# A change to a kernel

A Trainium2 kernel in raw Bass. Each change is traced through the code before it is run; then its result is given, and at the end why.

## The inputs

From the reference program:

~~~python
kernel_name = 'mk_xattn_seq_d1_seqx_r2_5eebc4'
~~~

The reference program's inputs, by name, type and shape:

~~~text
x: float32 [2, 2048, 512]
ctx_768: float32 [2, 77, 384]
mask_BxS2_if1: int32 [2, 77]
L0_xattn_Wq: float32 [512, 4096]
L0_xattn_Wk: float32 [384, 4096]
L0_xattn_Wv: float32 [384, 4096]
L0_xattn_Wo: float32 [4096, 512]
L0_xattn_gamma: float32 [512]
L0_xattn_beta: float32 [512]
~~~

## The kernel

This version passes the check below. Parts that the changes do not touch are left out, as marked.

~~~python
from contextlib import ExitStack
import concourse.bass as bass
from concourse import mybir
F32 = mybir.dt.float32
F32R = mybir.dt.float32r
I32 = mybir.dt.int32
ALU = mybir.AluOpType
ACT = mybir.ActivationFunctionType
AX_X = mybir.AxisListType.X
P = 128
BANK = 512
EPS = 1e-5
# ... lines 13 to 15 left out
STRIP = 32
# ... lines 17 to 23 left out
        self.batches, self.keys = mask.shape
        self.heads = w_proj.shape[0]
        self.dim = w_proj.shape[2] * P
        self.dim_t = self.dim // P
        self.row = self.heads * self.keys
        self.half = self.row // 2
        self.kept = self.keys - 1
        self.kept_toks = self.batches * self.kept
        self.kept_row = self.heads * self.kept
        self.kept_half = self.kept_row // 2
        self.slot = self.keys + self.keys % 2
# ... lines 35 to 44 left out
def build(nc, x_tiles, x_rows, ctx_t, wk, wq_t, wv, wo, mask, gamma, beta, out, turned):
    s = Shapes(x_tiles, ctx_t, wk, wo, mask)
    T, H, USES = s.tiles, s.heads, 2 * s.heads
    W_RING, XT_RING, X_RING, OUT_RING = 3, 2, 3, 3
    FIRST_TURNED, FIRST_ON_X = 3, 2
    CHUNK = 2
    CHUNKS = T // CHUNK
    WARM_UP = 8
    FREE_VW = 3
    FULL_PROJ, FULL_OUT = 3, 2
    RESTS_OF_VECTOR = (USES - 1,)
    STRIPS = P // STRIP
# ... lines 57 to 63 stand in the diff
    T_PARTS = [(n, b) for b in range(s.batches) for n in T_ORDER]
    t_no = {part: n + 1 for n, part in enumerate(T_PARTS)}
    assert CHUNK == 2 and s.per_batch % 2 == 0
    with ExitStack() as stack:
        def sb(name, shape, dt=F32):
            return stack.enter_context(nc.sbuf_tensor(name, shape, dt))
        def sem(name):
            return stack.enter_context(nc.semaphore(name))
        ctx_sb = sb("ctx_sb", [P, s.ctx_t, s.toks])
        with ExitStack() as early:
            ctx_rel = early.enter_context(nc.sbuf_tensor("ctx_rel", [P, s.ctx_t, s.kept_toks], F32))
# ... lines 75 to 81 left out
        mask_low = sb("mask_low", [P, s.toks])
        s1 = sb("s1", [P, s.kept_half])
# ... lines 84 to 86 left out
        with ExitStack() as late:
# ... lines 88 to 98 left out
            x_in = [lt(f"x_in{n}", [P, CHUNK, s.model]) for n in range(X_RING)]
            xo_hi, xo_lo = [xo_hi0, xo_hi1], [xo_lo0, xo_lo1]
        with ExitStack() as raw:
            w_proj_sb = [raw.enter_context(nc.sbuf_tensor(f"w_proj{n}", [P, s.dim_t, s.ctx_t, P], F32))
                         for n in range(W_RING)]
            w_out_sb = [raw.enter_context(nc.sbuf_tensor(f"w_out{n}", [P, s.model_t, s.dim_t, P], F32))
# ... lines 105 to 110 left out
        a_hi = sb("a_hi", [P, s.model_t, s.batches, s.kept_row], F32R)
        sb("gap9", [P, s.model_t * s.batches * s.heads])
        a_lo = sb("a_lo", [P, s.model_t, s.batches, s.kept_row], F32R)
        sb("gap10", [P, s.model_t * s.batches * s.heads])
        w_proj_hi, wo_lo_odd, t_sb = [], [], []
        def vw_and_proj(name, n):
            with ExitStack() as early:
                early.enter_context(nc.sbuf_tensor(f"vw_first{n}", [P, FREE_VW, s.batches, s.model], F32R))
                w_proj_hi.append(early.enter_context(nc.sbuf_tensor(f"w_proj_hi{n}", [P, s.dim_t, s.ctx_t, P], F32R)))
# ... lines 120 to 129 left out
        with ExitStack() as spare:
            first_keys = spare.enter_context(nc.sbuf_tensor("first_keys", [P, s.dim_t, s.toks], F32))
# ... lines 132 to 138 left out
        t_hi, t_lo = [t_hi0, t_hi1], [t_lo0, t_lo1]
        with ExitStack() as early:
            strip_sb = early.enter_context(nc.sbuf_tensor("strip_sb", [P, 2, s.model], F32))
        c12 = sb("c12", [P, s.half])
# ... lines 143 to 145 left out
        neg_max = [sb(f"neg_max{n}", [P, H]) for n in range(2)]
        sums = [sb(f"sums{n}", [P, H]) for n in range(2)]
        inv_sums = sb("inv_sums", [P, H])
        stats = sb("stats", [P, 15])
# ... lines 150 to 163 left out
        c2 = sb("c2", [P, s.row])
        u2_w2 = sb("u2_w2", [P, 2, s.kept_half])
        sb("gap14", [P, 2 * (s.half - s.kept_half)])
        u2, w2 = u2_w2[:, 0, :], u2_w2[:, 1, :]
        prob = [sb("prob0", [P, s.row]), prob1]
# ... lines 169 to 173 left out
        prob_t = sb("prob_t", [P, STRIPS, s.key_t, STRIP])
        centred = [sb(f"centred{n}", [P, s.model]) for n in range(2)]
        out_sb = [sb(f"out_sb{n}", [P, s.model]) for n in range(OUT_RING)]
# ... lines 177 to 184 stand in the diff
        ps_out = pairs[3]
# ... lines 186 to 195 stand in the diff
        ld_second = [sem(f"ld_second{n}") for n in range(s.dim_t)]
        ld_third = [sem(f"ld_third{n}") for n in range(2)]
        ld_w_proj = [sem(f"ld_w_proj{n}") for n in range(W_RING)]
        ld_w_out = [sem(f"ld_w_out{n}") for n in range(W_RING)]
        ld_xt = [sem(f"ld_xt{n}") for n in range(XT_RING)]
        ld_x = [sem(f"ld_x{n}") for n in range(X_RING)]
        ld_rest = sem("ld_rest")
        stored = [sem(f"stored{n}") for n in range(OUT_RING)]
        stored_last = sem("stored_last")
        pe_proj, pe_outp = sem("pe_proj"), sem("pe_outp")
        pe_pt, pe_out = sem("pe_pt"), sem("pe_out")
        pe_last, pe_prod = sem("pe_last"), sem("pe_prod")
# ... lines 208 to 214 stand in the diff
        dve_kv_lo, dve_rest = sem("dve_kv_lo"), sem("dve_rest")
        dve_a_lo, dve_vw_lo = sem("dve_a_lo"), sem("dve_vw_lo")
        dve_max, dve_inv, dve_prob = sem("dve_max"), sem("dve_inv"), sem("dve_prob")
        dve_pt_lo, dve_resid, dve_stats, dve_mv = sem("dve_pt_lo"), sem("dve_resid"), sem("dve_stats"), sem("dve_mv")
        pool_eps, dve_t, dve_t_lo = sem("pool_eps"), sem("dve_t"), sem("dve_t_lo")
        dve_comb, dve_half_max = sem("dve_comb"), sem("dve_half_max")
        dve_rel, dve_first_keys, act_last_key = sem("dve_rel"), sem("dve_first_keys"), sem("act_last_key")
        dve_centred, dve_last = sem("dve_centred"), sem("dve_last")
        pool_const, pool_p_lo = sem("pool_const"), sem("pool_p_lo")
        pool_rstd, pool_out = sem("pool_rstd"), sem("pool_out")
        pool_sum, pool_xo_lo = sem("pool_sum"), sem("pool_xo_lo")
        pool_o_lo, pool_v_rest, pool_turned = sem("pool_o_lo"), sem("pool_v_rest"), sem("pool_turned")
        pool_rest = sem("pool_rest")
        dve_zero, dve_turn, act_turn = sem("dve_zero"), sem("dve_turn"), sem("act_turn")
# ... lines 229 to 235 stand in the diff
            return DMA_INC * (n // ring + 1)
        def toks_of(u):
            return s.kept_toks if u < H else s.toks
        def first(pair, u):
            return pair[:, :, 0:toks_of(u)]
        def second(pair, u):
            return pair[:, :, toks_of(u):2 * toks_of(u)]
# ... lines 243 to 252 left out
        def kept_heads(t):
            return t.rearrange("p (h k) -> p h k", k=s.kept)
        def kept_of(t):
            return t.rearrange("p (h k) -> p h k", k=s.keys)[:, :, 0:s.kept]
        def last_of(t):
            return t.rearrange("p (h k) -> p h k", k=s.keys)[:, :, s.kept]
        def by_batch(ap):
            return ap.rearrange("p m (b k) -> p m b k", b=s.batches)
        def head_cols(t, half, h):
            rows = t[:, 2 * half:2 * half + 2, :, h * s.kept:(h + 1) * s.kept]
            apart = s.kept_row + (place(h, 1) - h) * s.kept
# ... lines 264 to 268 left out
        def block_of(chunk, tile, half):
            cols = slice(half * KT * P, (half + 1) * KT * P)
            return xt_in[chunk % XT_RING][:, tile, cols].rearrange("p (k q) -> p k q", q=P)
        def right(a, b, half, cols):
            return a[:, half * KT:(half + 1) * KT, b, cols * s.kept_half:(cols + 1) * s.kept_half]
        def t_at(t, a, n, b):
            return right(a, b, 0, 1) if n == T3 else t[b][:, n, :, :]
# ... lines 276 to 287 left out
        def values(u, k, low):
            at = low * s.toks + s.rest
# ... lines 290 to 309 left out
        def vw_bank(h):
            return pairs[3][:, 0, 0:s.model] if h == H - 1 else ps_vw
        def strips_moved(count):
            return DMA_INC * (s.batches + 1) * count
        def xo_lo_done(p, n):
            return SPLITS * p + n
# ... lines 316 to 322 stand in the diff
            return nth_product(p, 3 if p == 0 else 4)
        def use_w_out(u):
            return use(u - (W_RING if u % W_RING == 0 else 0), W_RING)
        def use_w_proj(u):
            return use(u - (W_RING if u % W_RING < 2 else 0), W_RING)
        def right_steps(b):
            x, y, z, w = t_sb[2 * b][:, :, :], t_sb[1][:, :, :], sum_z, sum_w
            hi = [[right(a_hi, b, half, cols).bitcast(F32) for cols in range(2)] for half in range(2)]
            lo = [[right(a_lo, b, half, cols).bitcast(F32) for cols in range(2)] for half in range(2)]
            return [(z, hi[0][1], lo[0][1], ALU.add), (w, z, hi[0][0], ALU.subtract), (x, w, lo[0][0], ALU.subtract),
# ... lines 333 to 338 left out
        def steps_of(n):
            at = T_ORDER.index(n)
# ... lines 341 to 356 left out
        def batch_of(p):
            return 2 * p // s.per_batch
# ... lines 359 to 363 left out
        def _(sp):
# ... lines 365 to 381 left out
            def load_w_proj(u):
                src = (wk, wv)[u // H][u % H]
# ... lines 384 to 393 left out
            def load_w_out(u):
                src = (wq_t, wo)[u // H][u % H]
# ... lines 396 to 477 left out
        def _(pe):
# ... lines 479 to 512 left out
            def project(u):
                for m in range(s.dim_t):
# ... lines 515 to 519 left out
                    mm = short_product(ps_proj[half], m % 2, w_proj_hi[u % 2], w_proj_lo[u % W_RING],
# ... lines 521 to 523 left out
            def out_product_full(u):
# ... lines 525 to 528 left out
                for m in range(s.model_t):
# ... lines 530 to 536 left out
                    mm = full_product(first(ps_outp[half], u), w_out_sb[u % W_RING], kv_full[u], m, s.dim_t)
# ... lines 538 to 542 left out
            def out_product(u):
# ... lines 544 to 546 left out
                for m in range(s.model_t):
# ... lines 548 to 552 left out
                    mm = short_product(ps_outp[half], m % 2, w_out_hi[u % 2], w_out_lo[u % W_RING],
# ... lines 554 to 556 left out
            def value_product(u):
# ... lines 558 to 567 left out
                for k in range(s.dim_t):
# ... lines 569 to 575 left out
                    for n, (low, w) in enumerate(passes):
                        mm = pe.matmul(vw_bank(h), values(u, k, low), w[:, k, :], start=(k == 0 and n == 0),
                                       stop=(k == s.dim_t - 1 and n == len(passes) - 1))
                mm.then_inc(pe_outp, 1)
            def value_strips(u):
# ... lines 581 to 587 left out
                for k in range(s.dim_t):
                    for g in range(STRIPS):
                        mm = pe.matmul(ps_strips[g * STRIP:(g + 1) * STRIP, h % 2, :], v_rest[u % 2][:, k, :],
                                       w[:, k, g * P:(g + 1) * P], start=(k == 0), stop=(k == s.dim_t - 1))
                mm.then_inc(pe_outp, 1)
            def product(p, bank, left, right_hi, right_lo, begin=True):
                hi, lo = xo_hi[p % 2], xo_lo[p % 2]
                passes = [(hi, right_hi), (hi, right_lo), (lo, right_hi)]
                for k in range(KT):
                    for n, (xs, r) in enumerate(passes):
                        mm = pe.matmul(bank, xs[:, left, k, :], kept_heads(r[:, k, :]),
                                       start=(begin and k == 0 and n == 0),
                                       stop=(k == KT - 1 and n == len(passes) - 1),
                                       skip_group_check=not begin)
                mm.then_inc(pe_prod, 1)
            def first_product(p):
                b = batch_of(p)
                pe.wait_ge(act_seed, p + 1)
                pe.wait_ge(act_xo_hi, SPLITS * p + 1)
                pe.wait_ge(pool_xo_lo, xo_lo_done(p, 1))
                product(p, kept_a, A11, right(a_hi, b, 0, 0), right(a_lo, b, 0, 0), False)
            def product_s2(p):
# ... lines 610 to 647 stand in the diff
                    pe.wait_ge(dve_pt_lo, i)
                else:
                    pe.wait_ge(dve_vw_lo, 2 * H)
                    pe.wait_ge(act_strip, H // 2)
                for j in range(s.key_t - 1):
                    pe.transpose(ps_pt[:, j // 4, (j % 4) * P:(j % 4 + 1) * P], mains_of(prob[i % 2][:, :])[:, j, :],
                                 identity[:, :])
                j = s.key_t - 1
                mm = pe.transpose(ps_pt[0:s.rest_rows, j // 4, (j % 4) * P:(j % 4 + 1) * P],
                                  prob_rest[i % 2][:, 0:s.rest_rows], identity[:, :])
                mm.then_inc(pe_pt, 1)
            def rows_of(j):
                return P if j < s.key_t - 1 else s.rest_rows
            def out_rows(i):
# ... lines 662 to 670 left out
                for j in range(s.key_t):
                    rows = rows_of(j)
                    if i % s.per_batch == 0 and j == s.key_t - 1:
                        pe.wait_ge(pool_rest, b + 1)
                    for n, (ps, v) in enumerate(passes):
                        mm = pe.matmul(ps_out[:, i % 2, 0:s.model], ps[0:rows, j, :], v[0:rows, j, b, :],
                                       start=(not on_x and j == 0 and n == 0),
                                       stop=(j == s.key_t - 1 and n == len(passes) - 1), skip_group_check=on_x)
                mm.then_inc(pe_out, 1)
            def last_out_rows():
                b = LAST // s.per_batch
                pe.wait_ge(dve_pt_lo, LAST + 1)
                pe.wait_ge(act_x, 1)
                hi, lo = pt_hi[LAST % 2], pt_lo[LAST % 2]
                passes = [(hi, vw_hi), (hi, vw_lo), (lo, vw_hi)]
                for half in range(2):
                    cols = slice(half * COLS, (half + 1) * COLS)
# ... lines 688 to 694 stand in the diff
                pe.matmul(pairs[3][:, 0, 0:s.model], ones[:, 0:P], ones[:, :], start=True, stop=True)
            pe.wait_ge(ld_ctx, DMA_INC)
            project_full(0)
            for u in range(USES):
                if u + 1 < USES and whole(u + 1):
                    project_full(u + 1)
                elif u + 1 < USES:
# ... lines 702 to 721 left out
            product_on_a(1)
# ... lines 723 to 725 left out
            out_rows(0)
            transpose_prob(1)
            for p in range(2, NPAIRS):
# ... lines 729 to 737 stand in the diff
                    product_on_a(p)
                    product_s3(p)
                    product_s4(p)
# ... lines 741 to 743 left out
                if p == NPAIRS - 1:
# ... lines 745 to 752 left out
        def _(act):
            for w, ld, to in ((wk[0], ld_first, w_proj_sb[0]), (wk[1], ld_second, w_proj_sb[1])):
                for m in range(0, s.dim_t, 2):
                    act.dma_start(tile_cols(to, m), tile_cols(w, m)).then_inc(ld[m], DMA_INC)
            act.dma_start(mask_sb[:, :], mask.rearrange("b k -> (b k)").partition_broadcast(P)).then_inc(ld_mask, DMA_INC)
            def round_rel():
                act.wait_ge(dve_rel, 1)
                act.activation(rel_split[:, :, 0:s.kept_toks], ctx_rel[:, :, :], ACT.Copy).then_inc(act_ctx_hi, 1)
            def round_w_proj(u):
# ... lines 762 to 764 left out
                for half in range(2):
                    act.activation(half_cols(w_proj_hi[u % 2], half), half_cols(w_proj_sb[u % W_RING], half),
                                   ACT.Copy).then_inc(act_p_hi, 1)
# ... lines 768 to 774 left out
            def round_kv(u):
                if u >= 2:
                    act.wait_ge(pe_outp, 2 * (u - 1))
                to = first_keys if u == 0 else kv_full[u] if whole_out(u) else kv_split(u)
# ... lines 779 to 783 left out
            def take_out_product(u, half):
                act.wait_ge(pe_outp, 2 * u + half + 1)
                act.activation(head_cols(a_hi, half, u), by_batch(first(ps_outp[half], u)), ACT.Copy).then_inc(act_a_hi, 1)
            def split_vw(h):
# ... lines 788 to 790 left out
                elif h // 2 == FREE_VW:
                    act.wait_ge(dve_t_lo, t_no[T4, 0])
                    act.wait_ge(dve_t, t_done(T2, 1))
# ... lines 794 to 799 left out
            def take_strips(pair):
                act.wait_ge(pe_outp, strips_done(2 * pair + 1))
                if pair > 0:
                    act.wait_ge(ld_rest, strips_moved(pair))
                for g in range(STRIPS):
                    e = act.activation(strip_sb[0:s.rest_toks, :, g * P:(g + 1) * P],
                                       ps_strips[g * STRIP:g * STRIP + s.rest_toks, :, :], ACT.Copy)
                e.then_inc(act_strip, 1)
            def split_rest(b):
                if b == 0:
                    act.wait_ge(ld_rest, strips_moved(H // 2))
                    act.wait_ge(dve_t_lo, len(T_PARTS))
                act.activation(vw_hi[0:s.rest_rows, s.key_t - 1, b, :], rest_rows[0:s.rest_rows, b, :], ACT.Copy)\
                   .then_inc(act_vw_hi, 1)
            def last_keys(p):
                act.wait_ge(dve_mask, 1)
                if p > 0:
                    act.wait_ge(act_exp, 2 * p)
# ... lines 818 to 826 stand in the diff
                    act.wait_ge(dve_t, s.batches * T_STEPS[T4])
                    act.wait_ge(dve_t_lo, t_no[T2, s.batches - 1])
                    act.wait_ge(dve_mask, 1)
                else:
                    act.wait_ge(act_exp_a, p)
                b = batch_of(p)
                low = mask_low[:, b * s.keys:(b + 1) * s.keys].unsqueeze(1).to_broadcast([P, HALF_HEADS, s.keys])
                act.activation(scores_a, low, ACT.Copy, scale=2.0).then_inc(act_seed, 1)
            def exps_first(p):
                i = 2 * p
                act.wait_ge(dve_half_max, p + 1)
                for h in range(H):
                    if h == H // 2:
                        e.then_inc(act_exp_a, 1)
                        if p + 1 < NPAIRS:
                            seed(p + 1)
                        if p == 0:
                            last_keys(0)
                            round_later_sums(1)
                        elif 2 <= p < NPAIRS - 1:
# ... lines 847 to 853 stand in the diff
            def exps_second(p):
                i = 2 * p + 1
# ... lines 856 to 862 stand in the diff
                act.wait_ge(dve_t, t_done(n, b))
                act.activation(t_at(t_hi, a_hi, n, b), t_sum(n, b), ACT.Copy).then_inc(act_t_hi, 1)
            def round_blocks(p):
                c = p
                act.wait_ge(ld_xt[c % XT_RING], use(c, XT_RING))
                if p >= 2:
                    act.wait_ge(pe_prod, PRODUCTS * (p - 1))
                elif p == 1:
# ... lines 871 to 873 left out
                act.activation(xo_hi[p % 2][:, A11:A12 + 1, :, :],
                               xt_in[c % XT_RING][:, 0, :].rearrange("p (b k q) -> p b k q", b=2, q=P),
                               ACT.Copy).then_inc(act_xo_hi, 1)
                act.activation(xo_hi[p % 2][:, A22, :, :], block_of(c, 1, 1), ACT.Copy).then_inc(act_xo_hi, 1)
# ... lines 878 to 880 left out
            def round_first_sums(p):
                act.wait_ge(pool_sum, 4 * p + 2)
                act.activation(xo_hi[p % 2][:, S1:S2 + 1, :, :], x_sum[:, 0:2, :, :], ACT.Copy).then_inc(act_xo_hi, 1)
# ... lines 884 to 894 stand in the diff
                src = prob_t[:, :, :, :].rearrange("p a t q -> p t a q")
                act.activation(pt_blocks.rearrange("p t (a q) -> p t a q", q=STRIP), src, ACT.Copy).then_inc(act_turn, 1)
            def split_pt(i):
# ... lines 898 to 903 left out
                act.activation(pt_hi[i % 2][:, :, :], pt_blocks, ACT.Copy).then_inc(act_pt_hi, 1)
            def scale(i):
# ... lines 906 to 908 left out
                act.activation(c, c, ACT.Copy, scale=rstd[i % 2][:, 0:1]).then_inc(act_scaled, 1)
            def scale_first_half(i):
                c = centred[i % 2][:, 0:COLS]
                act.wait_ge(pool_rstd, i + 1)
                act.wait_ge(dve_centred, i + 1)
                act.activation(c, c, ACT.Copy, scale=rstd[i % 2][:, 0:1]).then_inc(act_scaled, 1)
            def put_x(i):
                c = i // CHUNK
                act.wait_ge(ld_x[c % X_RING], use(c, X_RING))
                act.wait_ge(dve_centred, i - 1)
                act.activation(ps_out[:, i % 2, 0:s.model], x_in[c % X_RING][:, i % CHUNK, :], ACT.Copy).then_inc(act_x_in, 1)
# ... lines 920 to 928 stand in the diff
                if u + 1 < USES:
                    round_kv(u + 1)
                if u == H:
# ... lines 932 to 961 left out
                if (u - H) % 2 == 0:
                    take_strips((u - H) // 2)
                if u == H + 6:
# ... lines 965 to 975 stand in the diff
            round_blocks(2)
# ... lines 977 to 988 stand in the diff
                    split_pt(a - 3)
                if p == 2:
                    split_pt(a - 2)
                    put_x(a - 2)
                if p + 1 < NPAIRS:
# ... lines 994 to 999 left out
                else:
                    scale(a - 4)
                    if p + 1 < NPAIRS:
                        round_first_sums(p + 1)
                if p > 3:
                    put_x(a - 2)
                    split_pt(a - 2)
                exps_first(p)
# ... lines 1008 to 1014 stand in the diff
            split_pt(T - 2)
            last_x()
            scale(T - 4)
            split_pt(T - 1)
            scale(T - 3)
            scale_first_half(T - 2)
            act.wait_ge(dve_last, 3)
            act.dma_start(out[LAST * P:T * P, COLS:s.model], out_sb[LAST % OUT_RING][:, COLS:s.model])\
               .then_inc(stored_last, DMA_INC)
        @block.vector
        def _(dve):
            def relate_ctx():
                dve.wait_ge(ld_ctx, DMA_INC)
                for b in range(s.batches):
                    keys = ctx_sb[:, :, b * s.keys:(b + 1) * s.keys]
                    base = keys[:, :, s.kept:s.keys].to_broadcast([P, s.ctx_t, s.kept])
                    mm = dve.tensor_tensor(ctx_rel[:, :, b * s.kept:(b + 1) * s.kept], keys[:, :, 0:s.kept], base,
                                           ALU.subtract)
                mm.then_inc(dve_rel, 1)
# ... lines 1034 to 1037 left out
            def relate_first_keys():
                for half in range(2):
                    tiles = slice(2 * half, 2 * half + 2)
                    keys = by_batch(first_keys[:, tiles, :])
# ... lines 1042 to 1049 left out
            def split_w_out(u, halves=range(2)):
                to = w_out_lo[u % W_RING] if u < H else values_lo(u)
# ... lines 1052 to 1078 left out
            def take_out_product(u, half):
                pair = ps_outp[half]
# ... lines 1081 to 1099 left out
            def right_sum(b, first, last):
                for k in range(first, last):
                    if k == 0:
                        dve.wait_ge(dve_a_lo, 2 * H)
                    if k == 0 and b > 0:
                        dve.wait_ge(dve_t_lo, t_no[T2, b - 1])
                    elif k == T_STEPS[T2]:
                        dve.wait_ge(dve_t_lo, t_no[T2, b])
                    if b or k:
                        dve.wait_ge(dve_t, b * T_STEPS[T4] + k)
                    to, x, y, op = t_steps[b][k]
                    dve.tensor_tensor(to, x, y, op).then_inc(dve_t, 1)
            def split_t(n, b):
                dve.wait_ge(act_t_hi, t_no[n, b])
# ... lines 1114 to 1138 stand in the diff
                return t.rearrange("p (h k) -> p h k", k=s.keys)
            def max_c11(p):
                a = 2 * p
                dve.wait_ge(pe_prod, c11_done(p))
                if p > 0:
# ... lines 1144 to 1177 stand in the diff
                dve.reciprocal(inv, sums[i % 2][:, :]).then_inc(dve_inv, 1)
                dve.wait_ge(dve_inv, i + 1)
                scales = inv.rearrange("p (j n) -> p j n", n=2).unsqueeze(3)
                if i >= 2 and by_transfer(i - 2):
                    dve.wait_ge(dve_turn, turn_no(i - 2) + 1)
                elif i >= 2:
                    dve.wait_ge(pe_pt, pt_no(i - 2) + 1)
                dve.tensor_tensor(prob_rest[i % 2][:, 0:s.rest_rows].rearrange("p (j n k) -> p j n k", n=2, k=s.rest),
                                  ends_of(prob[i % 2][:, :], H // 2), scales.to_broadcast([P, H // 2, 2, s.rest]), ALU.mult)
                mains = mains_of(prob[i % 2][:, :]).rearrange("p j (n k) -> p j n k", n=2)
                dve.tensor_tensor(mains, mains, scales.to_broadcast([P, H // 2, 2, s.main]), ALU.mult)\
                   .then_inc(dve_prob, 1)
            def turn_blocks(i):
                dve.wait_ge(dve_prob, i + 1)
# ... lines 1192 to 1195 left out
                to = blocks_t[:, :, :, :].rearrange("p g t q -> p t g q")
# ... lines 1197 to 1215 left out
            def moments(i):
# ... lines 1217 to 1224 left out
                dve.bn_stats(stats[:, 6:12], y).then_inc(dve_stats, 1)
                dve.wait_ge(dve_stats, i + 1)
# ... lines 1227 to 1231 left out
            def centre(i, y):
                mv = mean_var[i % 2]
# ... lines 1234 to 1239 left out
                dve.scalar_tensor_tensor(out=centred[i % 2][:, :], in0=y, scalar=mv[:, 0:1], in1=gamma_sb[:, :],
                                         op0=ALU.subtract, op1=ALU.mult).then_inc(dve_centred, 1)
            def finish(i, cols):
# ... lines 1243 to 1245 left out
                dve.wait_ge(stored[last], DMA_INC * (i // OUT_RING))
                dve.scalar_tensor_tensor(out=out_sb[last][:, cols], in0=centred[i % 2][:, cols],
                                         scalar=rstd[i % 2][:, 0:1], in1=beta_sb[:, cols], op0=ALU.mult,
# ... lines 1249 to 1262 stand in the diff
            split_rel()
            relate_first_keys()
            bias_of_mask()
# ... lines 1266 to 1531 left out
    _, keys, ctx_width = ctx_768.shape
    dim = 512
    heads = L0_xattn_Wk.shape[1] // dim
# ... lines 1535 to 1565 left out
~~~

## The check

Each version is built for the chip and then run in the instruction-level simulator with its race detector on. The run must end, and the outputs must be finite and agree with the reference within bounds. A version can fail by a data race, a semaphore race, a deadlock, NaN or inf, wrong values, a read of memory that it has not written, or a refusal by the build. The simulator fills memory that was never written with NaN and refuses most reads of bytes that still belong to an earlier tile.

## Change 1, to the kernel above

~~~diff
--- before.py
+++ after.py
@@ -57,7 +57,8 @@
     NPAIRS = T // 2
     A11, A12, A22, S1, S2, S3, S4 = range(7)
     T1, T2, T4, T3 = range(4)
-    PRODUCTS, SPLITS, COMBINED = 7, 4, 5
+    PRODUCTS, SPLITS = 7, 4
+    APART, COMBINED, IN_BANKS = 2, 5, 2
     KT = s.model_t // 2
     T_ORDER = (T1, T3, T2, T4)
     T_STEPS = {T1: 3, T3: 5, T2: 6, T4: 8}
@@ -177,8 +178,7 @@
         rstd = [rstd0, sb("rstd1", [P, 1])]
         pairs = [stack.enter_context(nc.psum_tensor(f"pair{n}", [P, 2, 512], F32)) for n in range(4)]
         ps_scores = pairs[1::-1]
-        bank_a, bank_b = ps_scores[0][:, 0, :], ps_scores[0][:, 1, :]
-        bank_d, bank_e = ps_scores[1][:, 0, :], ps_scores[1][:, 1, :]
+        bank_a = ps_scores[0][:, 0, :]
         ps_pt = pairs[2]
         pt_blocks = ps_pt[:, :, :].rearrange("p a n -> p (a n)")[:, 0:s.key_t * P]\
             .rearrange("p (j q) -> p j q", q=P)
@@ -186,10 +186,13 @@
         ps_proj = pairs[0:2]
         ps_outp = pairs[2:4]
         HALF_HEADS = s.heads // 2
-        slots_a = bank_a[:, 0:HALF_HEADS * s.slot].rearrange("p (h k) -> p h k", k=s.slot)
-        scores_a, kept_a = slots_a[:, :, 0:s.keys], slots_a[:, :, 0:s.kept]
+        slots = [pair[:, :, 0:HALF_HEADS * s.slot].rearrange("p a (h k) -> p a h k", k=s.slot) for pair in ps_scores]
+        (scores_a, scores_e), (kept_a, kept_e) = [[slots[0][:, n, :, 0:keys] for n in range(2)] for keys in (s.keys, s.kept)]
+        scores_bd = slots[1][:, :, :, 0:s.keys]
+        kept_b, kept_d = [slots[1][:, n, :, 0:s.kept] for n in range(2)]
         ps_vw = pairs[2][:, 0, 0:s.model]
         ps_strips = pairs[2][:, 1, 0:2 * P].rearrange("p (u c) -> p u c", u=2)
+        inverses = pairs[2][:, 1, 2 * P:2 * P + H]
         sum_z, sum_w = pairs[1][:, :, 0:s.kept_half], pairs[3][:, :, 0:s.kept_half]
         ld_ctx, ld_mask, ld_gamma, ld_beta = sem("ld_ctx"), sem("ld_mask"), sem("ld_gamma"), sem("ld_beta")
         ld_first = [sem(f"ld_first{n}") for n in range(s.dim_t)]
@@ -208,7 +211,8 @@
         act_ctx_hi, act_p_hi, act_o_hi = sem("act_ctx_hi"), sem("act_p_hi"), sem("act_o_hi")
         act_kv_hi, act_a_hi, act_strip, act_vw_hi = sem("act_kv_hi"), sem("act_a_hi"), sem("act_strip"), sem("act_vw_hi")
         act_exp, act_pt_hi = sem("act_exp"), sem("act_pt_hi")
-        act_scaled, act_t_hi, act_xo_hi, act_s1 = sem("act_scaled"), sem("act_t_hi"), sem("act_xo_hi"), sem("act_s1")
+        act_scaled, act_t_hi, act_xo_hi, act_a11 = sem("act_scaled"), sem("act_t_hi"), sem("act_xo_hi"), sem("act_a11")
+        act_s1 = sem("act_s1")
         act_x = sem("act_x")
         act_exp_a, act_seed, act_x_in = sem("act_exp_a"), sem("act_seed"), sem("act_x_in")
         dve_mask, dve_ctx_lo, dve_o_lo = sem("dve_mask"), sem("dve_ctx_lo"), sem("dve_o_lo")
@@ -229,7 +233,13 @@
         kept_turn, ld_turn = sem("kept_turn"), sem("ld_turn")
         LAST = T - 1
         COLS = s.model // 2
-        last_ab = ps_scores[0][:, :, 0:COLS]
+        last_ae = ps_scores[0][:, :, 0:COLS]
+        def apart(p):
+            return p < APART
+        def sums_before(p):
+            return COMBINED * min(p, APART) + IN_BANKS * max(p - APART, 0)
+        def keys_put(p):
+            return 2 * (1 + (not apart(p)) + batch_of(p))
         def halves_of(t):
             return t.rearrange("p (a n) -> p a n", a=2)
         def use(n, ring):
@@ -316,7 +326,7 @@
         def nth_product(p, n):
             return PRODUCTS * p + n
         def s1_done(p):
-            return nth_product(p, 4 if p == 0 else 3)
+            return nth_product(p, 4 if p == 0 else 3 if apart(p) else 2)
         def s3_done(p):
             return nth_product(p, 5)
         def c11_done(p):
@@ -610,38 +620,48 @@
                 b = batch_of(p)
                 pe.wait_ge(act_xo_hi, SPLITS * p + 3)
                 pe.wait_ge(pool_xo_lo, xo_lo_done(p, 2))
-                if p > 0:
-                    pe.wait_ge(dve_comb, COMBINED * p)
-                product(p, kept_heads(bank_b[:, 0:s.kept_half]), S2, t_at(t_hi, a_hi, T2, b), t_at(t_lo, a_lo, T2, b))
+                if not apart(p):
+                    pe.wait_ge(act_a11, p + 1)
+                elif p > 0:
+                    pe.wait_ge(dve_comb, sums_before(p))
+                product(p, kept_b, S2, t_at(t_hi, a_hi, T2, b), t_at(t_lo, a_lo, T2, b), apart(p))
             def product_s1(p):
                 b = batch_of(p)
-                product(p, kept_heads(bank_d[:, 0:s.kept_half]), S1, t_at(t_hi, a_hi, T1, b), t_at(t_lo, a_lo, T1, b))
+                if not apart(p):
+                    pe.wait_ge(act_xo_hi, SPLITS * p + 3)
+                    pe.wait_ge(pool_xo_lo, xo_lo_done(p, 2))
+                    pe.wait_ge(act_exp, 2 * p - 1)
+                product(p, kept_d if apart(p) else kept_e, S1, t_at(t_hi, a_hi, T1, b), t_at(t_lo, a_lo, T1, b))
             def first_products(p):
                 first_product(p)
-                product_s2(p)
-                product_s1(p)
+                if apart(p):
+                    product_s2(p)
+                    product_s1(p)
+                else:
+                    product_s1(p)
+                    product_s2(p)
             def product_on_a(p):
                 b = batch_of(p)
-                pe.wait_ge(act_s1, p + 1)
+                pe.wait_ge(act_a11, p + 1)
                 product(p, kept_a, A12, right(a_hi, b, 1, 0), right(a_lo, b, 1, 0), False)
             def product_s3(p):
                 b = batch_of(p)
                 pe.wait_ge(act_xo_hi, SPLITS * p + 4)
                 pe.wait_ge(pool_xo_lo, xo_lo_done(p, 3))
-                pe.wait_ge(dve_comb, COMBINED * p + 1)
-                product(p, kept_heads(bank_b[:, 0:s.kept_half]), S3, t_at(t_hi, a_hi, T3, b), t_at(t_lo, a_lo, T3, b))
+                pe.wait_ge(dve_comb, sums_before(p) + 1)
+                product(p, kept_b, S3, t_at(t_hi, a_hi, T3, b), t_at(t_lo, a_lo, T3, b), apart(p))
             def last_products(p):
                 product_s4(p)
                 product_on_b(p)
             def product_s4(p):
                 b = batch_of(p)
-                pe.wait_ge(dve_comb, COMBINED * p + 2)
-                product(p, kept_heads(bank_d[:, 0:s.kept_half]), S4, right(a_hi, b, 1, 1), right(a_lo, b, 1, 1))
+                pe.wait_ge(dve_comb, sums_before(p) + (2 if apart(p) else 1))
+                product(p, kept_d if apart(p) else kept_e, S4, right(a_hi, b, 1, 1), right(a_lo, b, 1, 1), apart(p))
             def product_on_b(p):
                 b = batch_of(p)
                 pe.wait_ge(pool_xo_lo, xo_lo_done(p, 4))
-                pe.wait_ge(dve_comb, COMBINED * p + 3)
-                product(p, kept_heads(bank_b[:, 0:s.kept_half]), A22, t_at(t_hi, a_hi, T4, b), t_at(t_lo, a_lo, T4, b), False)
+                pe.wait_ge(dve_comb, sums_before(p) + (3 if apart(p) else 2))
+                product(p, kept_b, A22, t_at(t_hi, a_hi, T4, b), t_at(t_lo, a_lo, T4, b), False)
             def transpose_prob(i):
                 pe.wait_ge(dve_prob, i + 1)
                 if i >= 1:
@@ -688,7 +708,7 @@
                     for j in range(s.key_t):
                         rows = rows_of(j)
                         for n, (ps, v) in enumerate(passes):
-                            mm = pe.matmul(last_ab[:, half, :], ps[0:rows, j, :], v[0:rows, j, b, cols], start=False,
+                            mm = pe.matmul(last_ae[:, half, :], ps[0:rows, j, :], v[0:rows, j, b, cols], start=False,
                                            stop=(j == s.key_t - 1 and n == len(passes) - 1), skip_group_check=True)
                     mm.then_inc(pe_last, 1)
             for _ in range(WARM_UP):
@@ -729,9 +749,9 @@
                 a = 2 * p
                 first_products(p)
                 if p == 2:
+                    product_on_a(p)
                     transpose_prob(a - 2)
                     out_rows(a - 3)
-                    product_on_a(p)
                     product_s3(p)
                     last_products(p)
                 else:
@@ -818,9 +838,10 @@
                 else:
                     act.wait_ge(ld_rest, strips_moved(H // 2))
                 at = batch_of(p) * s.keys + s.kept
-                for scores in (c12, c2):
-                    heads = last_of(scores[:, :])
-                    act.activation(heads, mask_low[:, at:at + 1].to_broadcast([P, heads.shape[1]]), ACT.Copy, scale=2.0)\
+                for heads in (last_of(c12[:, :]), last_of(c2[:, :])) if apart(p) else (slots[0][:, 1, :, s.kept],
+                                                                                       slots[1][:, :, :, s.kept]):
+                    low = mask_low[:, at:at + 1] if len(heads.shape) == 2 else mask_low[:, at:at + 1].unsqueeze(1)
+                    act.activation(heads, low.to_broadcast(list(heads.shape)), ACT.Copy, scale=2.0)\
                        .then_inc(act_last_key, 1)
             def seed(p):
                 if p == 0:
@@ -847,7 +868,8 @@
                             round_later_sums(p + 1)
                         act.wait_ge(dve_max, i + 1)
                     at = h % HALF_HEADS * s.keys
-                    src = scores_a[:, h, :] if h < HALF_HEADS else c12[:, at:at + s.keys]
+                    src = scores_a[:, h, :] if h < HALF_HEADS else c12[:, at:at + s.keys] if apart(p) \
+                        else scores_e[:, h - HALF_HEADS, :]
                     e = act.activation(prob[i % 2][:, h * s.keys:(h + 1) * s.keys], src, ACT.Exp,
                                        bias=neg_max[i % 2][:, h:h + 1], accum_out=sums[i % 2][:, h:h + 1])
                 e.then_inc(act_exp, 1)
@@ -856,7 +878,8 @@
                 act.wait_ge(dve_max, i + 1)
                 for h in range(H):
                     cols = slice(h * s.keys, (h + 1) * s.keys)
-                    e = act.activation(prob[i % 2][:, cols], c2[:, cols], ACT.Exp,
+                    src = c2[:, cols] if apart(p) else scores_bd[:, h // HALF_HEADS, h % HALF_HEADS, :]
+                    e = act.activation(prob[i % 2][:, cols], src, ACT.Exp,
                                        bias=neg_max[i % 2][:, h:h + 1], accum_out=sums[i % 2][:, h:h + 1])
                 e.then_inc(act_exp, 1)
             def round_t(n, b):
@@ -884,11 +907,17 @@
             def round_later_sums(p):
                 act.wait_ge(pool_sum, 4 * p + 4)
                 act.activation(xo_hi[p % 2][:, S3:S4 + 1, :, :], x_sum[:, 2:4, :, :], ACT.Copy).then_inc(act_xo_hi, 1)
+            def copy_a11(p):
+                act.wait_ge(pe_prod, PRODUCTS * p + 1)
+                if not apart(p):
+                    act.wait_ge(dve_comb, sums_before(p))
+                elif p > 0:
+                    act.wait_ge(dve_comb, sums_before(p - 1) + 1)
+                act.activation(kept_heads(s1[:, :]) if apart(p) else kept_b, kept_a, ACT.Copy).then_inc(act_a11, 1)
             def copy_s1(p):
-                act.wait_ge(pe_prod, PRODUCTS * p + 1)
-                if p > 0:
-                    act.wait_ge(dve_comb, COMBINED * (p - 1) + 1)
-                act.activation(kept_heads(s1[:, :]), kept_a, ACT.Copy).then_inc(act_s1, 1)
+                act.wait_ge(pe_prod, s1_done(p))
+                act.wait_ge(dve_comb, sums_before(p))
+                act.activation(kept_heads(s1[:, :]), kept_e, ACT.Copy).then_inc(act_s1, 1)
             def take_turned(i):
                 act.wait_ge(ld_turn, STRIPS * DMA_INC * (turn_no(i) + 1))
                 act.wait_ge(dve_pt_lo, i)
@@ -920,9 +949,8 @@
             def last_x():
                 c = LAST // CHUNK
                 act.wait_ge(ld_x[c % X_RING], use(c, X_RING))
-                act.wait_ge(act_exp_a, NPAIRS)
-                act.wait_ge(dve_comb, COMBINED * NPAIRS)
-                act.activation(last_ab, halves_of(x_in[c % X_RING][:, LAST % CHUNK, :]), ACT.Copy).then_inc(act_x, 1)
+                act.wait_ge(act_exp, T - 1)
+                act.activation(last_ae, halves_of(x_in[c % X_RING][:, LAST % CHUNK, :]), ACT.Copy).then_inc(act_x, 1)
             round_rel()
             round_kv(0)
             for u in range(USES):
@@ -965,11 +993,11 @@
                     seed(0)
             round_blocks(1)
             split_vw_half(H - 1, 0)
-            copy_s1(0)
+            copy_a11(0)
             split_vw_half(H - 1, 1)
             round_first_sums(1)
             exps_first(0)
-            copy_s1(1)
+            copy_a11(1)
             exps_second(0)
             split_pt(0)
             split_rest(0)
@@ -977,12 +1005,17 @@
             round_sums(2)
             exps_first(1)
             split_rest(1)
+            copy_a11(2)
             split_pt(1)
             exps_second(1)
             for p in range(2, NPAIRS):
                 a = 2 * p
+                if p > 2:
+                    copy_a11(p)
                 copy_s1(p)
-                if p == 3:
+                if p == 2:
+                    last_keys(2)
+                if p > 2:
                     scale(a - 5)
                 if by_transfer(a - 3):
                     take_turned(a - 3)
@@ -1008,7 +1041,7 @@
                 if p == NPAIRS - 1:
                     split_pt(a - 1)
                 exps_second(p)
-                if p > 2:
+                if p > 2 and p + 1 == NPAIRS:
                     scale(a - 3)
                 if p + 1 < NPAIRS and new_batch(p + 1):
                     last_keys(p + 1)
@@ -1114,25 +1147,34 @@
                 dve.tensor_tensor(t_at(t_lo, a_lo, n, b), t_sum(n, b),
                                   t_at(t_hi, a_hi, n, b).bitcast(F32), ALU.subtract).then_inc(dve_t_lo, 1)
             def combine_first(p):
-                add_u2(p)
+                if apart(p):
+                    add_u2(p)
                 add_w2(p)
             def add_u2(p):
                 dve.wait_ge(pe_prod, PRODUCTS * p + 2)
-                dve.wait_ge(act_s1, p + 1)
+                dve.wait_ge(act_a11, p + 1)
                 if p > 0:
-                    dve.wait_ge(dve_comb, COMBINED * p)
-                dve.tensor_tensor(u2, bank_b[:, 0:s.kept_half], s1[:, :], ALU.add).then_inc(dve_comb, 1)
+                    dve.wait_ge(dve_comb, sums_before(p))
+                dve.tensor_tensor(kept_heads(u2), kept_b, kept_heads(s1[:, :]), ALU.add).then_inc(dve_comb, 1)
             def add_w2(p):
-                dve.wait_ge(pe_prod, s1_done(p))
-                dve.wait_ge(dve_comb, COMBINED * p + 1)
-                dve.tensor_tensor(w2, bank_d[:, 0:s.kept_half], u2, ALU.add).then_inc(dve_comb, 1)
+                if apart(p):
+                    dve.wait_ge(pe_prod, s1_done(p))
+                    dve.wait_ge(dve_comb, sums_before(p) + 1)
+                    dve.tensor_tensor(kept_heads(w2), kept_d, kept_heads(u2), ALU.add).then_inc(dve_comb, 1)
+                else:
+                    dve.wait_ge(pe_prod, nth_product(p, 3))
+                    dve.wait_ge(act_s1, p - APART + 1)
+                    dve.tensor_tensor(kept_e, kept_b, kept_heads(s1[:, :]), ALU.add).then_inc(dve_comb, 1)
             def combine_c22(p):
                 dve.wait_ge(pe_prod, s3_done(p))
-                dve.wait_ge(dve_comb, COMBINED * p + 2)
+                if apart(p):
+                    dve.wait_ge(dve_comb, sums_before(p) + 2)
                 if p > 0:
                     dve.wait_ge(act_exp, 2 * p)
-                dve.tensor_tensor(kept_of(c2[:, s.half:s.row]), kept_heads(bank_b[:, 0:s.kept_half]), kept_heads(w2),
-                                  ALU.add).then_inc(dve_comb, 1)
+                if apart(p):
+                    dve.tensor_tensor(kept_of(c2[:, s.half:s.row]), kept_b, kept_heads(w2), ALU.add).then_inc(dve_comb, 1)
+                else:
+                    dve.tensor_tensor(kept_d, kept_b, kept_heads(s1[:, :]), ALU.add).then_inc(dve_comb, 1)
             def max_of(to, src):
                 return dve.tensor_reduce(to, src, AX_X, ALU.max, negate=True)
             def by_keys(t):
@@ -1144,34 +1186,45 @@
                     dve.wait_ge(act_exp, a - 1)
                 max_of(neg_max[a % 2][:, 0:HALF_HEADS], scores_a).then_inc(dve_half_max, 1)
             def combine_c12(p):
-                add_c12(p)
+                if apart(p):
+                    add_c12(p)
                 max_c12(p)
             def add_c12(p):
                 dve.wait_ge(pe_prod, PRODUCTS * p + 6)
                 if p == 0:
                     dve.wait_ge(ld_rest, strips_moved(H // 2))
-                dve.tensor_tensor(kept_of(c12[:, :]), kept_heads(bank_d[:, 0:s.kept_half]), kept_heads(w2), ALU.add)\
-                   .then_inc(dve_comb, 1)
+                dve.tensor_tensor(kept_of(c12[:, :]), kept_d, kept_heads(w2), ALU.add).then_inc(dve_comb, 1)
             def max_c12(p):
                 a = 2 * p
-                dve.wait_ge(dve_comb, COMBINED * p + 4)
-                dve.wait_ge(act_last_key, 2 * (batch_of(p) + 1))
-                max_of(neg_max[a % 2][:, HALF_HEADS:H], by_keys(c12[:, :])).then_inc(dve_max, 1)
+                if apart(p):
+                    dve.wait_ge(dve_comb, sums_before(p) + 4)
+                else:
+                    dve.wait_ge(pe_prod, PRODUCTS * p + 6)
+                dve.wait_ge(act_last_key, keys_put(p))
+                max_of(neg_max[a % 2][:, HALF_HEADS:H], by_keys(c12[:, :]) if apart(p) else scores_e).then_inc(dve_max, 1)
             def combine_c21(p):
-                add_c21(p)
+                if apart(p):
+                    add_c21(p)
                 max_c2(p)
             def add_c21(p):
                 dve.wait_ge(pe_prod, PRODUCTS * p + 7)
-                dve.tensor_tensor(kept_of(c2[:, 0:s.half]), kept_heads(bank_b[:, 0:s.kept_half]), kept_heads(u2),
-                                  ALU.add).then_inc(dve_comb, 1)
+                dve.tensor_tensor(kept_of(c2[:, 0:s.half]), kept_b, kept_heads(u2), ALU.add).then_inc(dve_comb, 1)
             def max_c2(p):
                 a = 2 * p
-                dve.wait_ge(dve_comb, COMBINED * p + 5)
+                to = neg_max[(a + 1) % 2][:, :]
+                if apart(p):
+                    dve.wait_ge(dve_comb, sums_before(p) + 5)
+                else:
+                    dve.wait_ge(pe_prod, PRODUCTS * p + 7)
+                    dve.wait_ge(dve_comb, sums_before(p) + 2)
                 dve.wait_ge(act_exp, a)
-                dve.wait_ge(act_last_key, 2 * (batch_of(p) + 1))
-                max_of(neg_max[(a + 1) % 2][:, :], by_keys(c2[:, :])).then_inc(dve_max, 1)
+                dve.wait_ge(act_last_key, keys_put(p))
+                if apart(p):
+                    max_of(to, by_keys(c2[:, :])).then_inc(dve_max, 1)
+                else:
+                    max_of(to.rearrange("p (a h) -> p a h", a=2), scores_bd).then_inc(dve_max, 1)
             def normalise(i):
-                inv = bank_e[:, 0:H]
+                inv = inverses
                 dve.wait_ge(act_exp, i + 1)
                 if i > 0:
                     dve.wait_ge(dve_prob, i)
@@ -1249,14 +1302,14 @@
                                          op1=ALU.add).then_inc(dve_last, 1)
             def last_moments(half):
                 dve.wait_ge(pe_last, half + 1)
-                dve.bn_stats(stats[:, 6 * half:6 * half + 6], last_ab[:, half, :]).then_inc(dve_stats, 1)
+                dve.bn_stats(stats[:, 6 * half:6 * half + 6], last_ae[:, half, :]).then_inc(dve_stats, 1)
             def last_centre():
                 mv = mean_var[LAST % 2]
                 dve.wait_ge(dve_stats, LAST + 2)
                 aggregate(LAST, stats[:, :])
                 dve.wait_ge(dve_mv, LAST + 1)
                 dve.wait_ge(pool_out, LAST - 1)
-                dve.scalar_tensor_tensor(out=halves_of(centred[LAST % 2][:, :]), in0=last_ab, scalar=mv[:, 0:1],
+                dve.scalar_tensor_tensor(out=halves_of(centred[LAST % 2][:, :]), in0=last_ae, scalar=mv[:, 0:1],
                                          in1=halves_of(gamma_sb[:, :]), op0=ALU.subtract, op1=ALU.mult)\
                    .then_inc(dve_centred, 1)
             relate_ctx()
~~~

### Trace

1. Hunks in order.
- Constants: APART=2, IN_BANKS=2, COMBINED=5.
- PSUM names: `slots[0]` is pairs[1] (a = bank 0, e = bank 1). `slots[1]` is pairs[0] (b = bank 0, d = bank 1). `inverses` moves to pairs[2] bank 1, columns from 256.
- Semaphores: `act_a11` is added; `act_s1` is now only for later pairs.
- Helpers: `last_ae`, `apart`, `sums_before`, `keys_put`, `s1_done`.
- PE: S1 goes to `kept_e` from p=2, before S2. S2, S3 and S4 accumulate with `begin=False` from p=2. `product_on_a` moves earlier at p=2. The last tile goes to `last_ae`.
- ACT: `last_keys`, exp sources, `copy_a11`, `copy_s1`, `last_x`, call order and `scale` order.
- DVE: sums, maxima, `normalise` and the last moments take the new banks and counts.

2. Counts of `dve_comb`. `sums_before` gives 0, 5, 10, 12, 14 for p=0..4. Pairs 0 and 1 make u2, w2, c22, c12 and c21, which is 5. Pairs from 2 on make only `add_w2` and `combine_c22`, which is 2. At p=2, S3 and S4 wait for 11 (`add_w2` done) and `product_on_b` waits for 12. `max_c2` waits for 12. The thresholds match the increments.

3. `act_s1`. `copy_s1` is called from p=2 only, and `add_w2` waits for `p - APART + 1`, which is 1 at p=2. `act_a11` is incremented for every p by `copy_a11(0)`, `(1)`, `(2)`, then `if p > 2`. Both sequences agree.

4. `act_last_key`. `last_keys(0)` gives 2, and `keys_put` is 2 for pairs 0 and 1. `last_keys(2)` brings 4, and `keys_put(2)=2*(1+1+0)=4`. A new batch brings 6, and the formula gives 6. The last-key columns lie outside the kept columns, so no later product overwrites them. A `start` clears bits and not data, as the Trainium skill's PSUM page states.

5. Could the order deadlock at p=2? S1 waits for `act_exp` 3, given by `exps_first(1)`, which precedes `copy_a11(2)` on ACT. `copy_a11(2)` waits for `dve_comb` 10, the c21 sum of pair 1, whose printed wait is `pe_prod` 14; `exps_second(1)` is not needed for it. `copy_s1(2)` waits for `pe_prod` 16, which is A11 then S1, and neither waits on anything after it. S2 is the 17th, and `add_w2` waits for 17. No cycle appears in the printed waits.

6. Does a later pair overwrite a bank still being read? `kept_b` of pair p-1 is read by `exps_second(p-1)` on ACT. For p=3, `copy_a11(3)` follows it in ACT's strict FIFO, and S2 waits for `act_a11`. `kept_e` was read by `exps_first(p-1)`, and S1 waits for `act_exp, 2 * p - 1`. `kept_d` is rewritten by `combine_c22` after `act_exp, 2 * p`. These close.

7. `inverses` shares pairs[2] bank 1 with the transposed probabilities. Blocks with `j // 4 == 1` use that bank as well. Could `normalise(1)` meet ACT's `split_pt(0)`? `normalise` waits for `act_exp` 2 and `dve_prob` 1, and neither covers `split_pt(0)`. If DVE takes the low part of tile i-1 before `normalise(i)`, its wait on the high part covers PE and ACT. That DVE call order is left out, so this stays open and is not a finding.

8. Do the accumulations onto engine-written data find set bits? The rule in the PSUM page of the Trainium skill is that ACT and DVE writes do not change `has_written`, that `start` clears the whole 2 KiB bank, and that only addressed columns are set. For `kept_b`, pairs 0 and 1 run S2 with `begin=apart(p)=True` on the same kept columns. From p=2 every write there has `begin=False`, so A11 copied by ACT is added to. For `kept_e`, S1 sets the kept columns, DVE rewrites them, and S4 with `begin=False` adds onto them. Both are right.

9. The same question applies to the last tile. `last_x` copies x into `last_ae`, which is `ps_scores[0][:, :, 0:COLS]`, and PE accumulates with `start=False` from its first matmul. Every column of 0:COLS therefore needs a set bit in banks a and e. The model has four tiles: `head_cols` takes `2 * half:2 * half + 2`, and `ps_out` fits 0:model in 512 columns. So COLS=256.

10. Bank a: every score product on it passes `False` for `begin`. No printed score product clears its bits, so the change leaves that bank as it was.

11. Bank e: the call is `product(p, kept_d if apart(p) else kept_e, S1, ...)` with `begin` left at its default `True`. Each pair from 2 to NPAIRS-1 thus issues a matmul with `start=True` there. It clears the bits of all 512 columns and sets only `slots[0][:, 1, :, 0:kept]`. `slot = keys + keys % 2` exceeds `kept = keys - 1` by at least one column per head. With 77 keys, for example, kept columns are 0..75, 78..153, 156..231 and so on. Columns 76, 77, 154, 155, 232 and 233 stay clear inside 0:256.

12. Does anything set those bits before `last_out_rows`? S4 of the last pair writes `kept_e` only, so the same gaps remain. `add_w2`, `last_keys` and `last_x` run on DVE or ACT and change no bits. `last_out_rows` goes from `cols` directly to the `j` loop, with no matmul in between. The `ones` matmul covers pairs[3] bank 0, not this bank.

13. Could the gap fall beyond 256 for other shapes? Use of `u == H + 6` implies at least 8 heads (the count is even), so four or more slots share 512 columns and a slot is at most 128. At least one gap lies below 256 whatever the key count. The old second bank was `bank_b`, filled contiguously over `0:s.kept_half` without gaps, which the new layout removes.

14. Effect: for j=0, n=0, half=1, the matmul overwrites x in the gap columns, and later passes add only attention terms. The residual is lost in model columns 256+76 and so on, for all 128 rows of the last tile. `bn_stats` then takes those finite but wrong values, so the row moments shift too.

15. Weighing: the missing written-bits in bank e are certain on every schedule and give finite errors the size of x. The bank sharing of `inverses` is only possible, since the deciding DVE order is left out. Other counts close. The forecast is wrong values in the last tile, with a bank conflict as the lesser alternative.

Verdict before the run: it gives wrong values (chance of passing: 6 in 100).

### Result

The version failed with a data race.

~~~text
PsumBankConflict: PSUM bank conflict (core 0): DVE WRITE(pair2) and the earlier PE WRITE(pair2) both use PSUM bank 5, partitions 0-31, and nothing orders them: the earlier instruction is PE instruction #818 and engine DVE is only synchronized with PE instructions through #798.
Prior Instruction I-1476 :  PE Matmult out=[dt.float32@pair2_set+512:[[1024, 104], [1, 128]]] in=[dt.float32@identity_set:[[128, 128], [1, 128]], dt.float32@prob_rest1_set:[[128, 128], [1, 104]]] start_tensor_calc=True stop_tensor_calc=True is_transpose=True tile_size=(128, 128) tile_position=(0, 0)  update:S[pe_pt]++1
Current Instruction I-4388 : DVE Reciprocal wait:S[dve_prob]>=2 out=[dt.float32@pair2_set+768:[[1024, 128], [1, 8]]] in=[dt.float32@sums0_set:[[8, 128], [1, 8]]]  update:S[dve_inv]++1
~~~

## Trying a fix

Reciprocal I-4388 waits for dve_prob 2, so it is normalise(2). It writes inverses in pair2, bank 5. I-1476 is PE #818, the last transpose of tile 1 from prob_rest1; DVE is synchronized with PE only through #798. The change's inverses line shares that bank; waits for act_exp 3 and dve_prob 2 cover neither the transpose nor ACT's reads. A wait could form a cycle behind copy_a11(2), so inv goes to inv_sums in SBUF. Same slip: last_keys(2) writes banks b and e unordered with S2 and add_w2, and a new batch's last_keys with S1. S1 must wait for those writes, which must precede copy_s1(2). Steps 11 to 14 found the clear bits in bank e; matmuls before last_x must set them.

~~~diff
--- before.py
+++ after.py
@@ -193,5 +193,4 @@
         ps_vw = pairs[2][:, 0, 0:s.model]
         ps_strips = pairs[2][:, 1, 0:2 * P].rearrange("p (u c) -> p u c", u=2)
-        inverses = pairs[2][:, 1, 2 * P:2 * P + H]
         sum_z, sum_w = pairs[1][:, :, 0:s.kept_half], pairs[3][:, :, 0:s.kept_half]
         ld_ctx, ld_mask, ld_gamma, ld_beta = sem("ld_ctx"), sem("ld_mask"), sem("ld_gamma"), sem("ld_beta")
@@ -632,4 +631,5 @@
                     pe.wait_ge(pool_xo_lo, xo_lo_done(p, 2))
                     pe.wait_ge(act_exp, 2 * p - 1)
+                    pe.wait_ge(act_last_key, keys_put(p))
                 product(p, kept_d if apart(p) else kept_e, S1, t_at(t_hi, a_hi, T1, b), t_at(t_lo, a_lo, T1, b))
             def first_products(p):
@@ -665,4 +665,8 @@
             def transpose_prob(i):
                 pe.wait_ge(dve_prob, i + 1)
+                if i == LAST - 1:
+                    for n in range(COLS // P):
+                        pe.matmul(last_ae[:, 1, n * P:(n + 1) * P], identity[:, :], identity[:, :],
+                                  start=False, stop=True, skip_group_check=True)
                 if i >= 1:
                     pe.wait_ge(dve_pt_lo, i)
@@ -1013,7 +1017,7 @@
                 if p > 2:
                     copy_a11(p)
-                copy_s1(p)
                 if p == 2:
                     last_keys(2)
+                copy_s1(p)
                 if p > 2:
                     scale(a - 5)
@@ -1225,5 +1229,5 @@
                     max_of(to.rearrange("p (a h) -> p a h", a=2), scores_bd).then_inc(dve_max, 1)
             def normalise(i):
-                inv = inverses
+                inv = inv_sums[:, :]
                 dve.wait_ge(act_exp, i + 1)
                 if i > 0:
~~~

The reciprocals leave PSUM, and dve_prob already guards reuse of inv_sums. S1 now follows the last-key writes, and S2, add_w2 and S4 follow S1. The identity matmuls set every bit of 0:COLS in bank e after the last exponentials; split_pt(T - 2) likely waits for the following transposes before last_x overwrites the data. The risks are a left-out use of inv_sums, a cycle through the left-out DVE order, and a further bank conflict. Passing is somewhat likelier than not. Chance of passing: 66 in 100.

The patched version failed with a data race.

~~~text
RaceCondition: Single-core race (core 0)
WRITE(pair0) without proper synchronization with prior op READ(pair0) which is Activation instruction #208, but this WRITE is only synchronized with Activation instructions through #202.
Prior Instruction I-3366 : ACT Activation wait:S[dve_max]>=6 out=[dt.float32@prob1_set:[[616, 128], [1, 77]], dt.float32@sums1_set:[[8, 128], [1, 1]]] in=[dt.float32@pair0_set:[[1024, 128], [1, 77]], dt.float32@neg_max1_set:[[8, 128], [1, 1]], 1, 0] func=ActivationFunctionType.Exp 
Current Instruction I-3376 : ACT Activation wait:S[dve_comb]>=12 out=[dt.float32@pair0_set:[[1024, 128], [78, 4], [1, 76]]] in=[dt.float32@pair1_set:[[1024, 128], [78, 4], [1, 76]], 0, 1, 0] func=ActivationFunctionType.Copy  update:S[act_a11]++1
~~~

### A second try, on top of the first

The run shows no more of the first fault: the reciprocal conflict is gone, and a race that it hid now shows. I-3366 is in exps_second(2): it waits for dve_max 6, writes prob1 and reads bank b in pair0; it is Activation #208. I-3376 is copy_a11(3), with its wait for dve_comb 12. It writes kept_b, yet is ordered only after Activation #202. Step 6 closed this case by ACT's strict FIFO, but the check wants a completed read. The change set it off by making kept_b the target while giving copy_a11 no wait on act_exp. A repair can wait for act_exp 2 * p, raised by exps_second(p - 1). At p = 2 that count comes from exps_second(1), which stands after copy_a11(2) and reads c2 only, so the wait must start above APART.

~~~diff
--- before.py
+++ after.py
@@ -914,4 +914,6 @@
             def copy_a11(p):
                 act.wait_ge(pe_prod, PRODUCTS * p + 1)
+                if p > APART:
+                    act.wait_ge(act_exp, 2 * p)
                 if not apart(p):
                     act.wait_ge(dve_comb, sums_before(p))
~~~

For p = 3 the wait is act_exp 6, raised by the last exponential of exps_second(2), which precedes copy_a11(3) on ACT, so it closes the race without a cycle. S2 follows through act_a11. Other rewrites have cover: last_keys waits for act_exp 2 * p, last_x for T - 1, and on PE S1 for 2 * p - 1. What remains is a later conflict in left-out tail code or an ordering assumption about last_x. Passing is likelier than not. Chance of passing: 77 in 100.

The patched version passed the check.

The run confirms that both reported races are gone: `inv_sums` takes the reciprocals off bank 5, and the `act_exp` wait covers the reads of bank b. The first edit cures the bank conflict. The second answers the check's report; no run shows that a chip would go wrong there, since ACT's queue is strict FIFO and more exponentials stand between the reported read and the write. The passing run does not show whether the `act_last_key` wait, the moved `last_keys(2)` and the identity matmuls are each needed. The order before `last_x` was guessed from left-out lines of `split_pt`, and the run only reports no race there. The identity matmuls do not stand after all the last exponentials: `dve_prob` covers only `exps_first` of the last pair, the last reader of bank e, while `exps_second` of that pair reads banks b and d. The patch gives up PSUM scratch and S1(2)'s overlap with `exps_second(1)`. The patched version was not run on a chip.

## Why change 1 failed

The passing kernel kept the inverses in `bank_e`, the second bank of `pairs[0]`, away from the transposes. The change needed that bank for scores. In `normalise`, the `pe_pt` wait stands after the reciprocal and covers tile `i - 2` only, so it could not protect the new place.

The Trainium skill's PSUM page gives the rule: a TensorE write and a VectorE write at once in one bank and quadrant raise `PSUM_COLLISION`, even at disjoint columns, and the VectorE write is mostly dropped. A chip would be harmed whenever the two overlap.

The second race follows another rule: the check wants a wait or an explicit drain between ACT's read and its own later write of the same bytes. Before the change, `copy_s1` wrote `s1` in SBUF, whose reader is DVE, and its `dve_comb` wait covered that.

The trace in hindsight. Step 7 reached the right bank and dropped it. It tested `normalise(1)` against `split_pt(0)` on ACT, supposed a DVE split before the reciprocal, and closed with "this stays open and is not a finding". It never set `transpose_prob(i)` against `normalise(i + 1)`, which are released by the same `dve_prob` count.

Step 4 checked the counts of `act_last_key` but not the banks that `last_keys` writes. Step 6 took ACT's strict FIFO as enough for `copy_a11(3)`, and the first try left that in place; the second run refused it.

Steps 11 to 15 called wrong values certain and ranked the bank conflict below them, while the check reported the conflict. The first two runs ended in races, and the patched version sets those bits with its identity matmuls. By the skill's whole-bank clearing rule the concern stands for the code of change 1.

To carry over. When scratch or scores move to another PSUM bank, list every engine's access to that bank, the writing engine's own reads included, and find what orders the new write after each of them, be it a direct wait or a chain through another engine. Disjoint columns of one quadrant and a later wait for an older tile do not order two engines, and ACT's queue order alone did not satisfy the check when ACT rewrote bytes that it had read.
